# A change to a kernel

A Trainium2 kernel in raw Bass. Each change is traced through the code before it is run; then its result is given, and at the end why.

## The inputs

From the reference program:

~~~python
kernel_name = 'mk_flamingo_gated_d1_seqx_r4_5f485a'
~~~

The reference program's inputs, by name, type and shape:

~~~text
x: float32 [4, 512, 1024]
ctx_4096: float32 [4, 64, 1024]
g_xattn: float32 [1]
g_ffn: float32 [1]
L0_xattn_Wq: float32 [4096, 1024]
L0_xattn_Wk: float32 [1024, 1024]
L0_xattn_Wv: float32 [1024, 1024]
L0_xattn_Wd: float32 [1024, 4096]
L0_ffn_w_gate: float32 [512, 1024]
L0_ffn_s_wgate: float32 [512]
L0_ffn_w_up: float32 [512, 1024]
L0_ffn_s_wup: float32 [512]
L0_ffn_w_down: float32 [1024, 512]
L0_ffn_s_wdown: float32 [1024]
L0_ffn_inv_gate: float32 [1024]
L0_ffn_inv_up: float32 [1024]
L0_ffn_inv_inter: float32 [512]
~~~

## The kernel

This version passes the check below. Parts that the changes do not touch are left out, as marked.

~~~python
from contextlib import ExitStack
import numpy as np
import concourse.bass as bass
from concourse import mybir
F32 = mybir.dt.float32
F32R = mybir.dt.float32r
BF16 = mybir.dt.bfloat16
ACT = mybir.ActivationFunctionType
ALU = mybir.AluOpType
AX_X = mybir.AxisListType.X
P = 128
BATCH, SEQ, DIM = 4, 512, 1024
HEADS, KV_HEADS, HD, KEYS = 32, 8, 128, 64
FFN = 512
HALVES = 2
EC = DIM // P
FC = FFN // P
HTOK = BATCH * SEQ // HALVES
HTILES = HTOK // P
TILES = HALVES * HTILES
PTILES = SEQ // P
HKEYS = BATCH * KEYS // HALVES
PAIRS = HEADS // 2
UPP = HTILES // 2
GROUPS = KV_HEADS
UPG = 2 * UPP
UNITS = PAIRS * UPP
# ... lines 28 to 34 stand in the diff
MAGIC = 12582912.0
QMAX = 127.0
# ... lines 37 to 55 left out
def gated_block(nc, x, ctx_t, g_att, g_ffn, wq_t, wk_t, wv_t, wd_t, wg_t, wu_t, wo_t,
                s_gate, s_up, s_down, inv_gate, inv_up, inv_inter, consts, out):
    kv_dram = nc.dram_tensor("kv_scratch", (HALVES * GROUPS, P, 3, HKEYS), F32, kind="Internal").ap()
    x1_dram = nc.dram_tensor("x1_scratch", (TILES, P, DIM), F32, kind="Internal").ap()
    root = ExitStack()
    with root:
        def sem(name):
            return root.enter_context(nc.semaphore(name))
        def sb(stack, name, shape, dt):
            return stack.enter_context(nc.sbuf_tensor(name, [P] + shape, dt))
        cst = sb(root, "cst", [C_ATT], F32)
        eps = sb(root, "eps", [1], F32)
# ... lines 68 to 76 stand in the diff
        psum = root.enter_context(nc.psum_tensor("psum", [P, 8 * CH], F32))
# ... lines 78 to 94 stand in the diff
            with ExitStack() as over:
                xp_a = sb(over, "xp_a", [2, DIM], F32)
            vw_hi = sb(s, "vw_hi", [2, 2, DIM], F32R)
            with ExitStack() as over:
                xp_b = sb(over, "xp_b", [2, DIM], F32)
# ... lines 100 to 110 left out
            wq_st = sb(s, "wq_st", [2, CH], F32)
            wd_st = sb(s, "wd_st", [2, CH], F32)
            rot = sb(s, "rot", [2, CH], F32)
            red = sb(s, "red", [3, 4], F32)
# ... lines 115 to 125 stand in the diff
            uo = sb(s, "uo", [2, FFN], F32)
# ... lines 127 to 134 stand in the diff
            w_st = sb(s, "w_st", [3, EC * CH], F32)
            wg = sb(s, "wg", [EC, FFN], BF16)
            wu = sb(s, "wu", [EC, FFN], BF16)
            wo = sb(s, "wo", [FC, DIM], BF16)
            v_ig = sb(s, "v_ig", [DIM], F32)
            v_iu = sb(s, "v_iu", [DIM], F32)
            v_sd = sb(s, "v_sd", [DIM], F32)
# ... lines 142 to 158 stand in the diff
        wq_hi_done, wq_lo_done = sem("wq_hi_done"), sem("wq_lo_done")
        wd_hi_done, wd_lo_done = sem("wd_hi_done"), sem("wd_lo_done")
        k_in, v_in = sem("k_in"), sem("v_in")
        q_done, rope_mul, rope_done, qt_ps, qt_done = sem("q_done"), sem("rope_mul"), sem("rope_done"), sem("qt_ps"), sem("qt_done")
        s_done, mask_done, max_done, sub_done, exp_done = sem("s_done"), sem("mask_done"), sem("max_done"), sem("sub_done"), sem("exp_done")
        sum_done, rcp_done, p_done = sem("sum_done"), sem("rcp_done"), sem("p_done")
# ... lines 165 to 171 stand in the diff
        xb_in = [sem("xb_in0"), sem("xb_in1")]
        y_done, xg_done, xu_done = sem("y_done"), sem("xg_done"), sem("xu_done")
        amax_done, imax_done = sem("amax_done"), sem("imax_done")
        scale_done, inv_done, rg_done, ru_done = sem("scale_done"), sem("inv_done"), sem("rg_done"), sem("ru_done")
# ... lines 176 to 179 left out
        xi_done, iscale_done, iinv_done, ri_done = sem("xi_done"), sem("iscale_done"), sem("iinv_done"), sem("ri_done")
        ti_ps, qi_done, dn_ps = sem("ti_ps"), sem("qi_done"), sem("dn_ps")
        ogate_done, r_done, sum2_done = sem("ogate_done"), sem("r_done"), sem("sum2_done")
        out_store = [sem("out_store0"), sem("out_store1")]
# ... lines 184 to 195 stand in the diff
            return (xp_a if t < 4 else xp_b)[:, t % 2, :]
        def w_view(t):
            return t[:, :, :].rearrange("p b (c n) -> p b c n", n=256)
# ... lines 199 to 209 stand in the diff
                    sp.wait_ge(kv_hi_done, b - 1)
# ... lines 211 to 229 stand in the diff
                sp.dma_start(wq_st[:, k % 2, :], wq_t[0, :, k * CH:(k + 1) * CH]).then_inc(wq_in[k % 2], 16)
                sp.wait_ge(wd_hi_done, k - 1)
                sp.wait_ge(wd_lo_done, k - 1)
                sp.dma_start(wd_st[:, k % 2, :], wd_t[0, :, k * CH:(k + 1) * CH]).then_inc(wd_in[k % 2], 16)
# ... lines 234 to 253 left out
            for half in range(HALVES):
                with sp.Fori(0, GROUPS) as g:
                    for s in range(UPG):
# ... lines 257 to 261 left out
                            load_w(wd_st, wd_t, wd_hi_done, wd_lo_done, wd_in, pair, 2 * dt - 4, nxt)
                            load_w(wd_st, wd_t, wd_hi_done, wd_lo_done, wd_in, pair, 2 * dt - 3, nxt)
# ... lines 264 to 273 stand in the diff
                    for t in range(2, 6):
                        dst = xp_a if t < 4 else xp_b
                        sp.dma_start(dst[:, t % 2, :], x[HTILES + t, :, :]).then_inc(xl_in[t], 16)
                    for t in range(6, 8):
# ... lines 278 to 284 stand in the diff
            for w in (wq_in, wd_in):
                for k in range(2):
                    sp.wait_ge(w[k], 16 * 2 * (HALVES * PAIRS + 1))
            sp.wait_ge(wq_hi_done, 4 * (HALVES * PAIRS + 1))
# ... lines 289 to 305 stand in the diff
                        sp.wait_ge(y_done, i * 2 + (s + 1))
                        sp.dma_start(xa[:, s % 2, :], x1_dram[(i * 2 + (s + 2)) % TILES, :, :]).then_inc(xa_in[s % 2], 16)
                    if there(s - 2):
                        if there(s - 4):
                            sp.wait_ge(sum2_done, i * 2 + (s - 3))
                        sp.dma_start(xb[:, s % 2, :], x1_dram[i * 2 + (s - 2), :, :]).then_inc(xb_in[s % 2], 16)
# ... lines 312 to 318 stand in the diff
            for k in range(2):
                sp.wait_ge(xa_in[k], 16 * (TILES // 2 + 1))
                sp.wait_ge(out_store[k], 16 * (TILES // 2))
        @block.tensor
        def _(pe):
            def three(dst, a_hi, a_lo, b_hi, b_lo, start, stop):
# ... lines 325 to 334 stand in the diff
                    if m - 2 >= KVB:
                        pe.wait_ge(kv_out_lo, m - 1 - KVB)
                for j in range(2):
                    ins = pe.transpose(bank(2 + m % 2)[:, j * P:(j + 1) * P], kv_a[:, j * P:(j + 1) * P], ident)
                ins.then_inc(kv_tp, 1)
            for b in range(KVB):
                pe.wait_ge(kv_hi_done, b + 1)
                pe.wait_ge(kv_lo_done, b + 1)
# ... lines 343 to 348 stand in the diff
                    ins.then_inc(kv_ps, 1)
                    if m >= 1:
                        kv_turn(m - 1)
            kv_turn(2 * KVB - 1)
            for half in range(HALVES):
                for t in range(HTILES):
# ... lines 355 to 358 left out
                    for ec in range(EC):
                        ins = pe.transpose(bank(6 * (t % 2), 2)[:, ec * P:(ec + 1) * P],
# ... lines 361 to 364 left out
                def run(base, pair0, todo, there):
                    def queries(s, part):
# ... lines 367 to 376 left out
                        for ec in range(e0, e0 + 4):
                            ins = three(dst, xt_hi[:, ec, cols], xt_lo[:, ec, cols], w_view(wq_hi)[:, par, ec, :],
# ... lines 379 to 381 left out
                    def turn_queries(n):
                        pe.wait_ge(rope_done, base + (n + 1))
                        for j in range(4):
                            ins = pe.transpose(bank(T_BANK)[:, j * P:(j + 1) * P], rot[:, 0, j * P:(j + 1) * P], ident)
# ... lines 386 to 462 left out
            def ffn(i, todo, there):
                for s in todo:
# ... lines 465 to 476 left out
                    if there(s - 3):
                        pe.wait_ge(qi_clip, i * 2 + (s - 2))
                        for n in range(2):
                            for c in range(FC):
                                ins = pe.matmul(bank(6 + n), qi[:, (s - 3) % 2, c, :], wo[:, c, n * CH:(n + 1) * CH],
                                                start=(c == 0), stop=(c == FC - 1))
                        ins.then_inc(dn_ps, 1)
                    if there(s - 1):
# ... lines 485 to 487 left out
                        for ec in range(EC):
                            ins = pe.matmul(bank(5), qu[:, 1 - k, ec, :], wu[:, ec, :], start=(ec == 0), stop=(ec == EC - 1))
                        ins.then_inc(u_ps, 1)
                    if there(s):
                        pe.wait_ge(rg_done, i * 2 + (s + 1))
                        for ec in range(EC):
                            ins = pe.transpose(bank(0, 2)[:, ec * P:(ec + 1) * P], xg[:, k, ec * P:(ec + 1) * P], ident)
                        ins.then_inc(tg_ps, 1)
                    if there(s - 2):
# ... lines 497 to 499 left out
                        for c in range(FC):
                            ins = pe.transpose(bank(6)[:, c * P:(c + 1) * P], xi[:, k, c * P:(c + 1) * P], ident)
                        ins.then_inc(ti_ps, 1)
                    if there(s):
                        pe.wait_ge(ru_done, i * 2 + (s + 1))
                        for ec in range(EC):
                            ins = pe.transpose(bank(2, 2)[:, ec * P:(ec + 1) * P], xu[:, k, ec * P:(ec + 1) * P], ident)
                        ins.then_inc(tu_ps, 1)
            ffn(0, range(4), lambda n: n >= 0)
            with pe.Fori(2, TILES // 2) as i:
                ffn(i, range(2), lambda n: True)
# ... lines 511 to 520 stand in the diff
                act.wait_ge(kv_tp, m + 1)
                act.activation(k_all[:, g0:g0 + 2, cols] if m < KVB else v_all[:, 0, g0:g0 + 2, cols],
                               bank(2 + m % 2)[:, 0:KVC].rearrange("p (g k) -> p g k", g=2), ACT.Copy).then_inc(kv_out, 1)
# ... lines 524 to 526 left out
            def split_wd(k, count):
                act.wait_ge(wd_in[k % 2], count * 16)
                act.activation(wd_hi[:, k, :], wd_st[:, k % 2, :], ACT.Copy).then_inc(wd_hi_done, 1)
            for b in range(KVB):
                act.wait_ge(kv_in[b % 2], 16 * (b // 2 + 1))
# ... lines 532 to 556 stand in the diff
                        if n == 0 and hd == 0 and there(s - UPG):
                            act.wait_ge(o_ps, (base + (s - UPP)) * 4)
                        act.wait_ge(vw_ps, (pair0 + s // UPP) * 4 + (2 * n + hd + 1))
                        cols = slice(n * CH, (n + 1) * CH)
                        for bl in range(2):
                            rows = slice(64 * ((hd + bl) % 2), 64 * ((hd + bl) % 2) + 64)
                            act.activation(vw_hi[rows, par, bl, cols], bank(V_BANK + hd)[rows, :], ACT.Copy).then_inc(vw_hi_done, 1)
                    for s in todo:
                        par, dt = (s // UPP) % 2, s % UPP
                        nxt = pair0 + (s // UPP + 1)
                        if there(s) and dt < 2:
                            copy_values(s, 0)
                        if there(s):
                            if dt == 0 and there(s - UPP):
                                act.wait_ge(q_done, base + s)
                            split_wq(1 - par, dt, nxt * 2 + (dt // 2 + 1))
                        if there(s) and dt >= 2:
                            for k in (2 * dt - 4, 2 * dt - 3):
                                act.wait_ge(vw_ps, (pair0 + s // UPP) * 4 + (k + 1))
                                split_wd(k, nxt * 2 + (k // 2 + 1))
                        if there(s - 2):
                            act.wait_ge(pt_ps, base + (s - 1))
                            act.activation(pt_hi[:, s % 2, :, :], p_turned.rearrange("p (t n) -> p t n", t=2), ACT.Copy).then_inc(pt_hi_done, 1)
                        if there(s - 1):
                            act.wait_ge(qt_ps, base + s)
                            act.activation(q_t[:, :, :], bank(T_BANK).rearrange("p (j n) -> p j n", j=4), ACT.Copy).then_inc(qt_done, 1)
                        if there(s - 1):
                            act.wait_ge(sub_done, base + s)
# ... lines 585 to 601 stand in the diff
                               bias=shift2[:, bass.ds(n, 1)]).then_inc(y_done, 1)
            def ffn(i, todo, there):
                for s in todo:
                    k = s % 2
                    if there(s - 1):
                        act.wait_ge(tg_ps, i * 2 + s)
                        act.activation(qg[:, 1 - k, :, :].rearrange("p c n -> p (c n)"), bank(0, 2), ACT.Copy, bias=-MAGIC).then_inc(qg_done, 1)
                    if there(s - 3):
                        act.wait_ge(ti_ps, i * 2 + (s - 2))
                        act.activation(qi[:, (s - 3) % 2, :, :].rearrange("p c n -> p (c n)"), bank(6), ACT.Copy, bias=-MAGIC).then_inc(qi_done, 1)
                    if there(s - 1):
                        act.wait_ge(tu_ps, i * 2 + s)
                        act.activation(qu[:, 1 - k, :, :].rearrange("p c n -> p (c n)"), bank(2, 2), ACT.Copy, bias=-MAGIC).then_inc(qu_done, 1)
                    if there(s + 1):
                        if there(s - 1):
                            act.wait_ge(xu_done, i * 2 + s)
                            act.wait_ge(xg_done, i * 2 + s)
                        rows(i * 2 + (s + 1), 1 - k, i + (s + 1) // 2 + 1)
                    if there(s):
                        act.wait_ge(inv_done, i * 2 + (s + 1))
                        act.activation(xg[:, k, :], xg[:, k, :], ACT.Copy, scale=sc[:, k, 4:5], bias=MAGIC).then_inc(rg_done, 1)
                        act.activation(xu[:, k, :], xu[:, k, :], ACT.Copy, scale=sc[:, k, 5:6], bias=MAGIC).then_inc(ru_done, 1)
                    if there(s - 1):
                        act.wait_ge(go_done, i * 2 + s)
                        act.activation(sl[:, 1 - k, :], go[:, 1 - k, :], ACT.Silu).then_inc(sl_done, 1)
                    if there(s - 2):
                        act.wait_ge(iinv_done, i * 2 + (s - 1))
                        act.activation(xi[:, k, :], xi[:, k, :], ACT.Copy, scale=sc[:, k, 7:8], bias=MAGIC).then_inc(ri_done, 1)
                    if there(s) and s == 1 and not there(-1):
# ... lines 631 to 637 stand in the diff
        @block.gpsimd
# ... lines 639 to 646 stand in the diff
                lower(wq_lo[:, slot, cols], wq_st[:, k % 2, :], wq_hi[:, slot, cols], wq_lo_done)
            def split_wd(k, done):
                pool.wait_ge(wd_hi_done, done)
                lower(wd_lo[:, k, :], wd_st[:, k % 2, :], wd_hi[:, k, :], wd_lo_done)
# ... lines 651 to 653 left out
            for half in range(HALVES):
                def run(base, pair0, todo, there):
                    for s in todo:
                        par, dt = (s // UPP) % 2, s % UPP
                        if there(s - 1):
                            pool.wait_ge(rope_mul, base + s)
                            pool.tensor_tensor(rot[:, 0, :], rot[:, 0, :], rot[:, 1, :], ALU.add).then_inc(rope_done, 1)
                        if there(s):
                            split_wq(1 - par, dt, (pair0 + (s // UPP + 1)) * 4 + (dt + 1))
                        if there(s) and dt >= 2:
                            for k in (2 * dt - 4, 2 * dt - 3):
                                split_wd(k, (pair0 + (s // UPP + 1)) * 4 + (k + 1))
# ... lines 666 to 670 left out
            def ffn(i, todo, there):
                for s in todo:
                    k = s % 2
                    if there(s - 2):
                        pool.wait_ge(uo_done, i * 2 + (s - 1))
                        pool.wait_ge(sl_done, i * 2 + (s - 1))
                        pool.tensor_tensor(go[:, k, :], sl[:, k, :], uo[:, k, :], ALU.mult).then_inc(it_done, 1)
                    if there(s):
                        if there(s - 2):
                            pool.wait_ge(tu_ps, i * 2 + (s - 1))
                        pool.wait_ge(y_done, i * 2 + (s + 1))
                        pool.tensor_tensor(xu[:, k, :], yb[:, k, :], v_iu[:, :], ALU.mult).then_inc(xu_done, 1)
                    if there(s - 2):
                        pool.wait_ge(ib_done, i * 2 + (s - 1))
                        pool.tensor_tensor(xi[:, k, :], ib[:, k, :], v_ii[:, :], ALU.mult).then_inc(xi_done, 1)
                    if there(s - 4):
                        h = s % 2
                        pool.wait_ge(r_done, i * 2 + (s - 3))
                        pool.wait_ge(xb_in[h], (i + (s - 4) // 2) * 16 + 16)
                        pool.tensor_tensor(res[:, h, :], res[:, h, :], xb[:, h, :], ALU.add).then_inc(sum2_done, 1)
            ffn(0, range(4), lambda n: n >= 0)
            with pool.Fori(2, TILES // 2) as i:
                ffn(i, range(2), lambda n: True)
            ffn(0, range(TILES, TILES + 4), lambda n: n < TILES)
        @block.vector
        def _(dve):
# ... lines 697 to 708 stand in the diff
                if m >= KVB:
                    dve.tensor_copy(kv_a[:, :], bank(m % 2)[:, 0:KVC]).then_inc(kv_dve, 1)
                    return
                src, a, b = (v.rearrange("p (g d) -> p g d", g=2) for v in (bank(m % 2)[:, 0:KVC], kv_a[:, :], kv_b[:, :]))
# ... lines 713 to 720 stand in the diff
                g0, cols = 2 * (b % (KVB // 2)), slice(kt * P, (kt + 1) * P)
                dve.wait_ge(kv_out, m + 1)
                lower(v_all[:, 1, g0:g0 + 2, cols], bank(2 + m % 2)[:, 0:KVC].rearrange("p (g k) -> p g k", g=2),
                      v_all[:, 0, g0:g0 + 2, cols], kv_out_lo)
            def statistics(parts, src):
# ... lines 726 to 752 stand in the diff
                    if b >= 2:
                        dve.wait_ge(kv_ps, 2 * (b - 1))
                    lower(kv_lo[:, b % 2, :, :], kv_w[:, b % 2, :, :], kv_hi[:, b % 2, :, :], kv_lo_done)
                for m in (2 * b - 2, 2 * b - 1):
                    if m >= 0:
                        kv_rows(m)
# ... lines 759 to 778 stand in the diff
                    if half == 0:
                        if t >= 2:
                            dve.wait_ge(xt_ps, t - 1)
                        src = acc[:, t, :]
# ... lines 783 to 789 stand in the diff
                for t in range(HTILES):
                    dve.wait_ge(xt_hi_done, half * HTILES + t + 1)
                    lower(xt_lo[:, :, t * P:(t + 1) * P], bank(6 * (t % 2), 2).rearrange("p (c n) -> p c n", c=EC),
                          xt_hi[:, :, t * P:(t + 1) * P], xt_lo_done)
# ... lines 794 to 802 stand in the diff
                        cos = cst[:, C_COS + pt * HD:C_COS + (pt + 2) * HD].rearrange("p (t d) -> p t d", t=2)
                        sin = cst[:, C_SIN + pt * HD:C_SIN + (pt + 2) * HD].rearrange("p (t d) -> p t d", t=2)
                        dve.wait_ge(q_done, base + (n + 1))
# ... lines 806 to 809 left out
                        for a in range(2):
                            d, e = slice(64 * a, 64 * a + 64), slice(64 - 64 * a, 128 - 64 * a)
                            ins = dve.tensor_tensor(to[1][:, :, :, d], src[:, :, :, e],
# ... lines 813 to 835 left out
                    def add(n, c):
                        tile, cols = 2 * (n % UPP) + c // 2, slice((c % 2) * CH, (c % 2 + 1) * CH)
                        dve.wait_ge(o_ps, (base + n) * 4 + (c + 1))
                        src = bank(O_BANK + c % 2)
# ... lines 840 to 842 left out
                    def low_values(s, hd):
                        par, n = (s // UPP) % 2, s % UPP
                        cols = slice(n * CH, (n + 1) * CH)
                        for bl in range(2):
                            rows = slice(64 * ((hd + bl) % 2), 64 * ((hd + bl) % 2) + 64)
# ... lines 848 to 850 left out
                    for s in todo:
                        v = there(s) and s % UPP < 2
                        if there(s - 1):
# ... lines 854 to 859 stand in the diff
                        if there(s - 2):
                            dve.wait_ge(pt_hi_done, base + (s - 1))
                            lower(pt_lo[:, s % 2, :, :], p_turned.rearrange("p (t n) -> p t n", t=2), pt_hi[:, s % 2, :, :], pt_lo_done)
# ... lines 863 to 868 left out
                        if there(s - 2):
# ... lines 870 to 891 stand in the diff
            def greatest(top, src, done):
                dve.tensor_reduce(top, src, AX_X, ALU.max, apply_absolute_value=True).then_inc(done, 1)
            def clip(q, done):
                dve.tensor_scalar(q, q, QMAX, -QMAX, ALU.min, ALU.max).then_inc(done, 1)
            def ffn(i, todo, there):
                for s in todo:
# ... lines 898 to 936 left out
                    if there(s - 3):
# ... lines 938 to 942 left out
                        dve.scalar_tensor_tensor(out=res[:, h, :], in0=bank(6, 2), scalar=gscale[:, h:h + 1], in1=v_sd[:, :],
                                                 op0=ALU.mult, op1=ALU.mult).then_inc(r_done, 1)
                    if there(s - 2):
                        dve.tensor_tensor(gscale[:, k:k + 1], sc[:, k, 6:7], gates[:, 1:2], ALU.mult).then_inc(ogate_done, 1)
                    if there(s - 1):
# ... lines 948 to 954 stand in the diff
def kernel(x, ctx_4096, g_xattn, g_ffn, L0_xattn_Wq, L0_xattn_Wk, L0_xattn_Wv, L0_xattn_Wd, L0_ffn_w_gate, L0_ffn_s_wgate,
# ... lines 956 to 958 left out
    def rows(w, n):
# ... lines 960 to 979 left out
~~~

## The check

Each version is built for the chip and then run in the instruction-level simulator with its race detector on. The run must end, and the outputs must be finite and agree with the reference within bounds. A version can fail by a data race, a semaphore race, a deadlock, NaN or inf, wrong values, a read of memory that it has not written, or a refusal by the build. The simulator fills memory that was never written with NaN and refuses most reads of bytes that still belong to an earlier tile.

## Change 1, to the kernel above

~~~diff
--- before.py
+++ after.py
@@ -28,7 +28,6 @@
 CH = 512
 KVC = 256
 KVB = 2 * DIM // KVC
-SMALL = 3 * KVB + 12
 GAP = 18688 - 17408 - 1024 - 18
 SCALE = float(HD) ** -0.5
 EPS = 1e-5
@@ -68,9 +67,8 @@
         gates = sb(root, "gates", [2], F32)
         stat = sb(root, "stat", [2 * TILES, 6], F32)
         mv = sb(root, "mv", [TILES, 2], F32)
-        newton = sb(root, "newton", [3, TILES], F32)
+        newton = sb(root, "newton", [3, HTILES], F32)
         rstd1 = sb(root, "rstd1", [TILES], F32)
-        mean1 = sb(root, "mean1", [TILES], F32)
         rstd2 = sb(root, "rstd2", [TILES], F32)
         shift2 = sb(root, "shift2", [TILES], F32)
         ident = cst[:, C_ID:C_ID + P]
@@ -78,17 +76,17 @@
         def bank(b, n=1):
             return psum[:, b * CH:(b + n) * CH]
         with ExitStack() as s:
+            k_all = sb(s, "k_all", [GROUPS, BATCH * KEYS], F32)
+            v_all = sb(s, "v_all", [2, GROUPS, BATCH * KEYS], F32R)
             kcst = sb(s, "kcst", [C_ALL - C_ATT], F32)
+            kv_a = sb(s, "kv_a", [KVC], F32)
+            kv_b = sb(s, "kv_b", [KVC], F32)
             ctx = sb(s, "ctx", [EC, BATCH * KEYS], F32)
             ctx_hi = sb(s, "ctx_hi", [EC, BATCH * KEYS], F32R)
             ctx_lo = sb(s, "ctx_lo", [EC, BATCH * KEYS], F32R)
             kv_w = sb(s, "kv_w", [2, EC, KVC], F32)
             kv_hi = sb(s, "kv_hi", [2, EC, KVC], F32R)
             kv_lo = sb(s, "kv_lo", [2, EC, KVC], F32R)
-            kv_a = sb(s, "kv_a", [KVC], F32)
-            kv_b = sb(s, "kv_b", [KVC], F32)
-            k_all = sb(s, "k_all", [GROUPS, BATCH * KEYS], F32)
-            v_all = sb(s, "v_all", [2, GROUPS, BATCH * KEYS], F32R)
         with ExitStack() as s:
             pt_hi = sb(s, "pt_hi", [2, 2, P], F32R)
             pt_lo = sb(s, "pt_lo", [2, 2, P], F32R)
@@ -115,11 +113,8 @@
             xn = sb(s, "xn", [2, DIM], F32)
             acc = sb(s, "acc", [HTILES, DIM], F32)
         with ExitStack() as s:
-            xa = sb(s, "xa", [2, DIM], F32)
             xb = sb(s, "xb", [2, DIM], F32)
-            yb = sb(s, "yb", [2, DIM], BF16)
-            xg = sb(s, "xg", [2, DIM], F32)
-            xu = sb(s, "xu", [2, DIM], F32)
+            res = sb(s, "res", [2, DIM], F32)
             qg = sb(s, "qg", [2, EC, P], BF16)
             qu = sb(s, "qu", [2, EC, P], BF16)
             go = sb(s, "go", [2, FFN], F32)
@@ -127,8 +122,11 @@
             sl = sb(s, "sl", [2, FFN], F32)
             ib = sb(s, "ib", [2, FFN], BF16)
             qi = sb(s, "qi", [2, FC, P], BF16)
-            res = sb(s, "res", [2, DIM], F32)
             xi = sb(s, "xi", [2, FFN], F32)
+            xa = sb(s, "xa", [2, DIM], F32)
+            yb = sb(s, "yb", [2, DIM], BF16)
+            xg = sb(s, "xg", [2, DIM], F32)
+            xu = sb(s, "xu", [2, DIM], F32)
             sc = sb(s, "sc", [2, 8], F32)
             gscale = sb(s, "gscale", [2], F32)
             sb(s, "gap", [GAP], F32)
@@ -142,17 +140,20 @@
             v_ii = sb(s, "v_ii", [FFN], F32)
             v_sg = sb(s, "v_sg", [FFN], F32)
             v_su = sb(s, "v_su", [FFN], F32)
-        cst_in, kcst_in, ctx_in, gate_in = sem("cst_in"), sem("kcst_in"), sem("ctx_in"), sem("gate_in")
+        cst_in, kcst_in, gate_in = sem("cst_in"), sem("kcst_in"), sem("gate_in")
+        ctx_in = [sem("ctx_in0"), sem("ctx_in1")]
         kv_in = [sem("kv_in0"), sem("kv_in1")]
         eps_set, gate_done = sem("eps_set"), sem("gate_done")
-        ctx_hi_done, ctx_lo_done = sem("ctx_hi_done"), sem("ctx_lo_done")
+        ctx_hi_done = sem("ctx_hi_done")
+        ctx_lo_done = [sem("ctx_lo_done0"), sem("ctx_lo_done1")]
         kv_hi_done, kv_lo_done = sem("kv_hi_done"), sem("kv_lo_done")
         kv_ps, kv_dve, kv_tp, kv_out, kv_out_lo = sem("kv_ps"), sem("kv_dve"), sem("kv_tp"), sem("kv_out"), sem("kv_out_lo")
         kv_store = sem("kv_store")
         x_in = [sem(f"x_in{t}") for t in range(HTILES)]
-        xs_in = [sem("xs_in0"), sem("xs_in1")]
+        xs_in = sem("xs_in")
         xl_in = [sem(f"xl_in{t}") for t in range(HTILES)]
         part_done, stat_done, root_done, small_done, xn_done = sem("part_done"), sem("stat_done"), sem("root_done"), sem("small_done"), sem("xn_done")
+        norm2_done = sem("norm2_done")
         xt_ps, xt_hi_done, xt_lo_done = sem("xt_ps"), sem("xt_hi_done"), sem("xt_lo_done")
         wq_in = [sem("wq_in0"), sem("wq_in1")]
         wd_in = [sem("wd_in0"), sem("wd_in1")]
@@ -165,7 +166,7 @@
         pt_ps, pt_hi_done, pt_lo_done = sem("pt_ps"), sem("pt_hi_done"), sem("pt_lo_done")
         vw_ps, vw_hi_done, vw_lo_done = sem("vw_ps"), sem("vw_hi_done"), sem("vw_lo_done")
         o_ps, o_done = sem("o_ps"), sem("o_done")
-        x1_store = sem("x1_store")
+        x1_store = [sem(f"x1_store{t}") for t in range(HTILES)]
         fw_in = [sem("fw_in0"), sem("fw_in1"), sem("fw_in2")]
         fv_in, fw_done, wo_done = sem("fv_in"), sem("fw_done"), sem("wo_done")
         xa_in = [sem("xa_in0"), sem("xa_in1")]
@@ -184,12 +185,6 @@
         Q_BANK, T_BANK, S_BANK, O_BANK, V_BANK = 0, 2, 3, 4, 6
         scores = bank(S_BANK)[:, 0:2 * P]
         p_turned = bank(S_BANK)[:, 2 * P:4 * P]
-        stat_order = []
-        for b in range(KVB + 1):
-            stat_order += [b - 1] * (b >= 1) + [HTILES + b - 3] * (b >= 3)
-        stat_order += [TILES - 2, TILES - 1]
-        def taken(tile):
-            return stat_order.index(tile) + 1
         def rows_of(half, t):
             if half == 0 or t < 2 or t >= 6:
                 return xn[:, t % 2, :]
@@ -199,11 +194,10 @@
         block = root.enter_context(nc.Block())
         @block.sync
         def _(sp):
-            sp.dma_start(ctx[:, :, :], ctx_t).then_inc(ctx_in, 16)
-            def stat_rows(t):
-                if t >= 2:
-                    sp.wait_ge(part_done, taken(HTILES + t - 2))
-                sp.dma_start(xn[:, t % 2, :], x[HTILES + t, :, :]).then_inc(xs_in[t % 2], 16)
+            def load_ctx(c):
+                rows = slice(c * EC // 2, (c + 1) * EC // 2)
+                sp.dma_start(ctx[:, rows, :], ctx_t[:, rows, :]).then_inc(ctx_in[c], 16)
+            load_ctx(0)
             for b in range(KVB):
                 w, n = (wk_t, b) if b < KVB // 2 else (wv_t, b - KVB // 2)
                 if b >= 2:
@@ -211,19 +205,16 @@
                     sp.wait_ge(kv_lo_done, b - 1)
                 sp.dma_start(kv_w[:, b % 2, :, :], w[:, :, n * KVC:(n + 1) * KVC]).then_inc(kv_in[b % 2], 16)
                 if b == 0:
+                    load_ctx(1)
                     sp.dma_start(cst[:, :], consts[:, 0:C_ATT]).then_inc(cst_in, 16)
                     sp.dma_start(kcst[:, :], consts[:, C_ATT:C_ALL]).then_inc(kcst_in, 16)
                 if b == 1:
                     sp.dma_start(gates[:, 0:1], g_att.partition_broadcast(P)).then_inc(gate_in, 16)
                     sp.dma_start(gates[:, 1:2], g_ffn.partition_broadcast(P)).then_inc(gate_in, 16)
                 sp.dma_start(acc[:, b, :], x[b, :, :]).then_inc(x_in[b], 16)
-                if b >= 2:
-                    stat_rows(b - 2)
             for k in range(2):
                 sp.dma_start(wq_st[:, k, :], wq_t[0, :, k * CH:(k + 1) * CH]).then_inc(wq_in[k], 16)
                 sp.dma_start(wd_st[:, k, :], wd_t[0, :, k * CH:(k + 1) * CH]).then_inc(wd_in[k], 16)
-            stat_rows(6)
-            stat_rows(7)
             for k in range(2, 4):
                 sp.wait_ge(wq_hi_done, k - 1)
                 sp.wait_ge(wq_lo_done, k - 1)
@@ -264,10 +255,15 @@
                         if s == 0:
                             sp.wait_ge(vw_ps, g * 8 + (half * GROUPS * 8 + 2))
                             sp.dma_start(k_t[:, :], kv_dram[g + half * GROUPS, :, 0, :]).then_inc(k_in, 16)
+                        if half == 0 and s == 4:
+                            sp.wait_ge(xt_ps, HTILES)
+                            sp.wait_ge(part_done, g + HTILES)
+                            sp.dma_start(xn[:, 0, :], x[g + HTILES, :, :]).then_inc(xs_in, 16)
                         if s == 6:
                             sp.wait_ge(vw_ps, g * 8 + (half * GROUPS * 8 + 8))
                             load_v((g + (half * GROUPS + 1)) % (HALVES * GROUPS))
                 if half == 0:
+                    sp.wait_ge(part_done, TILES)
                     for t in range(2):
                         sp.dma_start(xn[:, t, :], x[HTILES + t, :, :]).then_inc(xl_in[t], 16)
                     sp.wait_ge(o_ps, (UNITS - UPP) * 4)
@@ -278,7 +274,7 @@
                         sp.wait_ge(xt_ps, HTILES + t - 5)
                         sp.dma_start(xn[:, t - 6, :], x[HTILES + t, :, :]).then_inc(xl_in[t], 16)
                     for t in range(HTILES):
-                        sp.wait_ge(x1_store, 16 * HTILES)
+                        sp.wait_ge(x1_store[t], 16)
                         sp.wait_ge(part_done, TILES + t + 1)
                         sp.dma_start(acc[:, t, :], x[HTILES + t, :, :]).then_inc(x_in[t], 16)
             sp.wait_ge(q_done, HALVES * UNITS)
@@ -289,17 +285,14 @@
             sp.wait_ge(wq_lo_done, 4 * (HALVES * PAIRS + 1))
             sp.wait_ge(wd_hi_done, 4 * (HALVES * PAIRS + 1))
             sp.wait_ge(wd_lo_done, 4 * (HALVES * PAIRS + 1))
+            for k in range(2):
+                sp.dma_start(xa[:, k, :], x1_dram[k, :, :]).then_inc(xa_in[k], 16)
             for n, w in enumerate((wg_t, wu_t)):
                 sp.dma_start(w_st[:, n, :], w).then_inc(fw_in[n], 16)
             sp.dma_start(w_st[:, 2, :], wo_t).then_inc(fw_in[2], 16)
             sp.wait_ge(qt_ps, HALVES * UNITS)
             for dst, src in ((v_ig, inv_gate), (v_iu, inv_up), (v_sd, s_down), (v_ii, inv_inter), (v_sg, s_gate), (v_su, s_up)):
                 sp.dma_start(dst[:, :], src.partition_broadcast(P)).then_inc(fv_in, 16)
-            sp.wait_ge(x1_store, TILES * 16)
-            sp.wait_ge(part_done, 2 * TILES)
-            sp.wait_ge(v_in, 32 * (HALVES * GROUPS + 1))
-            for k in range(2):
-                sp.dma_start(xa[:, k, :], x1_dram[k, :, :]).then_inc(xa_in[k], 16)
             def run(i, todo, there):
                 for s in todo:
                     if there(s):
@@ -312,7 +305,11 @@
                     if there(s - 3):
                         sp.wait_ge(sum2_done, i * 2 + (s - 2))
                         sp.dma_start(out[i * 2 + (s - 3), :, :], res[:, (s - 3) % 2, :]).then_inc(out_store[(s - 3) % 2], 16)
+            sp.wait_ge(o_ps, HALVES * UNITS * 4)
+            sp.wait_ge(v_in, 32 * (HALVES * GROUPS + 1))
             run(0, range(4), lambda n: n >= 0)
+            for t in range(HTILES):
+                sp.wait_ge(x1_store[t], 32)
             with sp.Fori(2, TILES // 2) as i:
                 run(i, range(2), lambda n: True)
             run(0, range(TILES, TILES + 3), lambda n: n < TILES)
@@ -325,10 +322,9 @@
                 pe.matmul(dst, a_hi, b_hi, start=start, stop=False)
                 pe.matmul(dst, a_hi, b_lo, start=False, stop=False)
                 return pe.matmul(dst, a_lo, b_hi, start=False, stop=stop)
-            pe.wait_ge(ctx_hi_done, 1)
-            pe.wait_ge(ctx_lo_done, 1)
-            pe.wait_ge(cst_in, 16)
             def kv_turn(m):
+                if m == 0:
+                    pe.wait_ge(cst_in, 16)
                 pe.wait_ge(kv_dve, m + 1)
                 if m >= 2:
                     pe.wait_ge(kv_out, m - 1)
@@ -343,6 +339,9 @@
                 for kt in range(2):
                     m = 2 * b + kt
                     for ec in range(EC):
+                        if m == 0 and ec % (EC // 2) == 0:
+                            pe.wait_ge(ctx_hi_done, 2 * ec // EC + 1)
+                            pe.wait_ge(ctx_lo_done[2 * ec // EC], 1)
                         cols = slice(kt * P, (kt + 1) * P)
                         ins = three(bank(m % 2)[:, 0:KVC], ctx_hi[:, ec, cols], ctx_lo[:, ec, cols],
                                     kv_hi[:, b % 2, ec, :], kv_lo[:, b % 2, ec, :], ec == 0, ec == EC - 1)
@@ -511,10 +510,11 @@
             ffn(0, range(TILES, TILES + 3), lambda n: n < TILES)
         @block.scalar
         def _(act):
-            act.wait_ge(gate_in, 32)
-            act.activation(gates[:, :], gates[:, :], ACT.Tanh).then_inc(gate_done, 1)
-            act.wait_ge(ctx_in, 16)
-            act.activation(ctx_hi[:, :, :], ctx[:, :, :], ACT.Copy).then_inc(ctx_hi_done, 1)
+            def split_ctx(c):
+                rows = slice(c * EC // 2, (c + 1) * EC // 2)
+                act.wait_ge(ctx_in[c], 16)
+                act.activation(ctx_hi[:, rows, :], ctx[:, rows, :], ACT.Copy).then_inc(ctx_hi_done, 1)
+            split_ctx(0)
             def kv_copy(m):
                 b, kt = m // 2, m % 2
                 g0, cols = 2 * (b % (KVB // 2)), slice(kt * P, (kt + 1) * P)
@@ -532,25 +532,30 @@
                 if b >= 2:
                     act.wait_ge(kv_ps, 2 * (b - 1))
                 act.activation(kv_hi[:, b % 2, :, :], kv_w[:, b % 2, :, :], ACT.Copy).then_inc(kv_hi_done, 1)
+                if b == 0:
+                    split_ctx(1)
                 if b >= 2:
                     kv_copy(2 * (b - 2))
                     kv_copy(2 * (b - 2) + 1)
             for m in range(2 * KVB - 4, 2 * KVB):
                 kv_copy(m)
+            act.wait_ge(eps_set, 1)
+            def root(n, half):
+                act.wait_ge(stat_done, HTILES * n)
+                act.activation(newton[:, 0, :], mv[:, half * HTILES:(half + 1) * HTILES, 1], ACT.Sqrt, bias=eps[:, 0:1]).then_inc(root_done, 1)
+            root(1, 0)
             for k in range(4):
                 split_wq(0, k, k // 2 + 1)
                 split_wd(k, k // 2 + 1)
-            act.wait_ge(eps_set, 1)
-            def root(n):
-                act.wait_ge(stat_done, TILES * n)
-                act.activation(newton[:, 0, :], mv[:, :, 1], ACT.Sqrt, bias=eps[:, 0:1]).then_inc(root_done, 1)
-            root(1)
-            act.wait_ge(kv_store, 16 * 6)
+            act.wait_ge(gate_in, 32)
+            act.activation(gates[:, :], gates[:, :], ACT.Tanh).then_inc(gate_done, 1)
             for half in range(HALVES):
                 for t in range(HTILES):
                     act.wait_ge(xt_ps, half * HTILES + t + 1)
                     act.activation(xt_hi[:, :, t * P:(t + 1) * P],
                                    bank(6 * (t % 2), 2).rearrange("p (c n) -> p c n", c=EC), ACT.Copy).then_inc(xt_hi_done, 1)
+                if half == 1:
+                    root(3, 0)
                 def run(base, pair0, todo, there):
                     def copy_values(s, hd):
                         par, n = (s // UPP) % 2, s % UPP
@@ -585,17 +590,22 @@
                             act.activation(prob[:, :, :], prob[:, :, :], ACT.Exp, scale=SCALE).then_inc(exp_done, 1)
                         if there(s) and dt < 2:
                             copy_values(s, 1)
+                        if s >= UNITS:
+                            store_rows(s - UNITS)
+                def store_rows(n):
+                    act.wait_ge(o_done, (half * UNITS + UNITS - UPP + n + 1) * 4)
+                    for t in (2 * n, 2 * n + 1):
+                        act.dma_start(x1_dram[half * HTILES + t, :, :], acc[:, t, :]).then_inc(x1_store[t], 16)
                 run(half * UNITS, half * PAIRS, range(UPG), lambda n: n >= 0)
                 with act.Fori(1, GROUPS) as g:
                     run(g * UPG + half * UNITS, g * 2 + half * PAIRS, range(UPG), lambda n: True)
+                if half == 0:
+                    root(2, 1)
                 run(half * UNITS, half * PAIRS, range(UNITS, UNITS + 3), lambda n: n < UNITS)
-                act.wait_ge(o_done, (half + 1) * UNITS * 4)
-                for t in range(HTILES):
-                    act.dma_start(x1_dram[half * HTILES + t, :, :], acc[:, t, :]).then_inc(x1_store, 16)
-            root(2)
+                store_rows(UPP - 1)
             act.wait_ge(fw_in[0], 16)
             act.activation(wg[:, :, :].rearrange("p c n -> p (c n)"), w_st[:, 0, :], ACT.Copy).then_inc(fw_done, 1)
-            act.wait_ge(small_done, SMALL)
+            act.wait_ge(norm2_done, 1)
             def rows(n, k, at):
                 act.wait_ge(xa_in[k], at * 16)
                 act.activation(yb[:, k, :], xa[:, k, :], ACT.Identity, scale=rstd2[:, bass.ds(n, 1)],
@@ -631,7 +641,10 @@
                         act.wait_ge(fw_in[2], 16)
                         act.activation(wo[:, :, :].rearrange("p c n -> p (c n)"), w_st[:, 2, :], ACT.Copy).then_inc(wo_done, 1)
             rows(0, 0, 1)
-            ffn(0, range(4), lambda n: n >= 0)
+            ffn(0, range(2), lambda n: n >= 0)
+            root(4, 1)
+            ffn(0, range(2, 4), lambda n: n >= 0)
+            act.wait_ge(norm2_done, 2)
             with act.Fori(2, TILES // 2 - 1) as i:
                 ffn(i, range(2), lambda n: True)
             ffn(0, range(TILES - 2, TILES + 3), lambda n: n < TILES)
@@ -639,8 +652,8 @@
         def _(pool):
             def lower(dst, full, hi, done):
                 pool.tensor_tensor(dst, full, hi.bitcast(F32), ALU.subtract).then_inc(done, 1)
-            pool.wait_ge(ctx_hi_done, 1)
-            lower(ctx_lo[:, :, :], ctx[:, :, :], ctx_hi[:, :, :], ctx_lo_done)
+            pool.wait_ge(ctx_hi_done, 2)
+            lower(ctx_lo[:, EC // 2:, :], ctx[:, EC // 2:, :], ctx_hi[:, EC // 2:, :], ctx_lo_done[1])
             def split_wq(slot, k, done):
                 pool.wait_ge(wq_hi_done, done)
                 cols = slice(k * CH, (k + 1) * CH)
@@ -697,12 +710,15 @@
             dve.memset(eps[:, 0:1], EPS).then_inc(eps_set, 1)
             def lower(dst, full, hi, done):
                 dve.tensor_tensor(dst, full, hi.bitcast(F32), ALU.subtract).then_inc(done, 1)
-            dve.wait_ge(kcst_in, 16)
+            dve.wait_ge(ctx_hi_done, 1)
+            lower(ctx_lo[:, 0:EC // 2, :], ctx[:, 0:EC // 2, :], ctx_hi[:, 0:EC // 2, :], ctx_lo_done[0])
             kcos = kcst[:, 0:HD].unsqueeze(1).broadcast_to([P, 2, HD])
             ksin = kcst[:, HD:2 * HD].unsqueeze(1).broadcast_to([P, 2, HD])
-            chain = 0
+            small = 0
             def kv_rows(m):
-                nonlocal chain
+                nonlocal small
+                if m == 0:
+                    dve.wait_ge(kcst_in, 16)
                 dve.wait_ge(kv_ps, m + 1)
                 if m >= 1:
                     dve.wait_ge(kv_tp, m)
@@ -713,8 +729,8 @@
                 dve.tensor_tensor(a, src, kcos, ALU.mult).then_inc(small_done, 1)
                 for d, e in ((slice(0, 64), slice(64, 128)), (slice(64, 128), slice(0, 64))):
                     dve.tensor_tensor(b[:, :, d], src[:, :, e], ksin[:, :, d], ALU.mult).then_inc(small_done, 1)
-                chain += 3
-                dve.wait_ge(small_done, chain)
+                small += 3
+                dve.wait_ge(small_done, small)
                 dve.tensor_tensor(kv_a[:, :], kv_a[:, :], kv_b[:, :], ALU.add).then_inc(kv_dve, 1)
             def kv_low(m):
                 b, kt = m // 2, m % 2
@@ -726,27 +742,30 @@
                 for n in range(2):
                     ins = dve.bn_stats(stat[:, 2 * parts + n, :], src[:, n * CH:(n + 1) * CH])
                 ins.then_inc(part_done, 1)
-            def aggregate(t):
-                dve.bn_aggr(mv[:, t, :], stat[:, 2 * t:2 * t + 2, :]).then_inc(stat_done, 1)
-            def reciprocal_root(n, done, at):
+            def aggregate(half, parts):
+                dve.wait_ge(part_done, parts)
+                for t in range(half * HTILES, (half + 1) * HTILES):
+                    dve.bn_aggr(mv[:, t, :], stat[:, 2 * t:2 * t + 2, :]).then_inc(stat_done, 1)
+            def reciprocal_root(n, half, done):
+                nonlocal small
                 dve.wait_ge(root_done, n)
                 dve.reciprocal(newton[:, 1, :], newton[:, 0, :]).then_inc(small_done, 1)
-                dve.wait_ge(small_done, at + 1)
+                dve.wait_ge(small_done, small + 1)
                 dve.tensor_tensor(newton[:, 2, :], newton[:, 1, :], newton[:, 1, :], ALU.mult).then_inc(small_done, 1)
-                dve.wait_ge(small_done, at + 2)
-                dve.scalar_tensor_tensor(out=newton[:, 2, :], in0=mv[:, :, 1], scalar=eps[:, 0:1], in1=newton[:, 2, :],
-                                         op0=ALU.add, op1=ALU.mult).then_inc(small_done, 1)
-                dve.wait_ge(small_done, at + 3)
+                dve.wait_ge(small_done, small + 2)
+                dve.scalar_tensor_tensor(out=newton[:, 2, :], in0=mv[:, half * HTILES:(half + 1) * HTILES, 1], scalar=eps[:, 0:1],
+                                         in1=newton[:, 2, :], op0=ALU.add, op1=ALU.mult).then_inc(small_done, 1)
+                dve.wait_ge(small_done, small + 3)
                 dve.tensor_scalar(newton[:, 2, :], newton[:, 2, :], -0.5, 1.5, ALU.mult, ALU.add).then_inc(small_done, 1)
-                dve.wait_ge(small_done, at + 4)
-                dve.tensor_tensor(done, newton[:, 1, :], newton[:, 2, :], ALU.mult).then_inc(small_done, 1)
-            def row_statistics(tile):
-                if tile < HTILES:
-                    dve.wait_ge(x_in[tile], 16)
-                    statistics(tile, acc[:, tile, :])
-                else:
-                    dve.wait_ge(xs_in[tile % 2], 16 * ((tile - HTILES) // 2 + 1))
-                    statistics(tile, xn[:, tile % 2, :])
+                dve.wait_ge(small_done, small + 4)
+                dve.tensor_tensor(done[:, half * HTILES:(half + 1) * HTILES], newton[:, 1, :], newton[:, 2, :], ALU.mult).then_inc(small_done, 1)
+                small += 5
+                dve.wait_ge(small_done, small)
+            def second_norm(n, half):
+                reciprocal_root(n, half, rstd2)
+                tiles = slice(half * HTILES, (half + 1) * HTILES)
+                dve.scalar_tensor_tensor(out=shift2[:, tiles], in0=mv[:, tiles, 0], scalar=-1.0, in1=rstd2[:, tiles],
+                                         op0=ALU.mult, op1=ALU.mult).then_inc(norm2_done, 1)
             for b in range(KVB + 1):
                 if b < KVB:
                     dve.wait_ge(kv_hi_done, b + 1)
@@ -759,20 +778,12 @@
                     if m - 2 >= KVB:
                         kv_low(m - 2)
                 if b >= 1:
-                    row_statistics(b - 1)
-                if b >= 3:
-                    row_statistics(HTILES + b - 3)
+                    dve.wait_ge(x_in[b - 1], 16)
+                    statistics(b - 1, acc[:, b - 1, :])
+            aggregate(0, HTILES)
             kv_low(2 * KVB - 2)
             kv_low(2 * KVB - 1)
-            row_statistics(TILES - 2)
-            row_statistics(TILES - 1)
-            dve.wait_ge(part_done, TILES)
-            for t in range(TILES):
-                aggregate(t)
-            dve.wait_ge(stat_done, TILES)
-            dve.tensor_copy(mean1[:, :], mv[:, :, 0]).then_inc(small_done, 1)
-            reciprocal_root(1, rstd1[:, :], 3 * KVB + 1)
-            dve.wait_ge(small_done, 3 * KVB + 6)
+            reciprocal_root(1, 0, rstd1)
             for half in range(HALVES):
                 def normalise(t):
                     tile = half * HTILES + t
@@ -783,7 +794,7 @@
                     else:
                         dve.wait_ge(xl_in[t], 16)
                         src = rows_of(half, t)
-                    dve.tensor_scalar(rows_of(half, t), src, mean1[:, tile:tile + 1], rstd1[:, tile:tile + 1],
+                    dve.tensor_scalar(rows_of(half, t), src, mv[:, tile, 0:1], rstd1[:, tile:tile + 1],
                                       ALU.subtract, ALU.mult).then_inc(xn_done, 1)
                 normalise(0)
                 normalise(1)
@@ -794,9 +805,9 @@
                     if t + 2 < HTILES:
                         normalise(t + 2)
                 if half == 1:
-                    for t in range(HTILES):
-                        statistics(t, acc[:, t, :])
-                def run(base, pair0, todo, there):
+                    aggregate(0, TILES + HTILES)
+                    second_norm(3, 0)
+                def run(base, pair0, todo, there, group):
                     def rope(n):
                         pt = 2 * (n % 2)
                         src = bank(Q_BANK + n % 2).rearrange("p (t h d) -> p t h d", t=2, h=2)
@@ -854,6 +865,9 @@
                             rope(s - 1)
                         if there(s - 2):
                             softmax_b(s - 2)
+                        new_rows = half == 0 and there(s) and s % UPG == 12
+                        if new_rows:
+                            dve.wait_ge(xs_in, group * 16 + 16)
                         if there(s - 3):
                             add(s - 3, 1)
                             add(s - 3, 2)
@@ -870,22 +884,24 @@
                             add(s - 2, 0)
                         if v:
                             low_values(s, 1)
-                run(half * UNITS, half * PAIRS, range(UPG), lambda n: n >= 0)
+                        if new_rows:
+                            for n in range(2):
+                                ins = dve.bn_stats(stat[:, bass.ds(group * 2 + (2 * HTILES + n), 1), :], xn[:, 0, n * CH:(n + 1) * CH])
+                            ins.then_inc(part_done, 1)
+                        if s >= UNITS:
+                            new_statistics(s - UNITS)
+                def new_statistics(n):
+                    dve.wait_ge(o_done, (half * UNITS + UNITS - UPP + n + 1) * 4)
+                    for t in (2 * n, 2 * n + 1):
+                        statistics(half * HTILES + t, acc[:, t, :])
+                run(half * UNITS, half * PAIRS, range(UPG), lambda n: n >= 0, 0)
                 with dve.Fori(1, GROUPS) as g:
-                    run(g * UPG + half * UNITS, g * 2 + half * PAIRS, range(UPG), lambda n: True)
-                run(half * UNITS, half * PAIRS, range(UNITS, UNITS + 3), lambda n: n < UNITS)
-            dve.wait_ge(o_done, HALVES * UNITS * 4)
-            for t in range(HTILES):
-                statistics(HTILES + t, acc[:, t, :])
-            dve.wait_ge(part_done, 2 * TILES)
-            for t in range(TILES):
-                aggregate(t)
-            at = 3 * KVB + 6
-            dve.wait_ge(stat_done, 2 * TILES)
-            reciprocal_root(2, rstd2[:, :], at)
-            dve.wait_ge(small_done, at + 5)
-            dve.scalar_tensor_tensor(out=shift2[:, :], in0=mv[:, :, 0], scalar=-1.0, in1=rstd2[:, :],
-                                     op0=ALU.mult, op1=ALU.mult).then_inc(small_done, 1)
+                    run(g * UPG + half * UNITS, g * 2 + half * PAIRS, range(UPG), lambda n: True, g)
+                if half == 0:
+                    aggregate(1, TILES)
+                    reciprocal_root(2, 1, rstd1)
+                run(half * UNITS, half * PAIRS, range(UNITS, UNITS + 3), lambda n: n < UNITS, 0)
+                new_statistics(UPP - 1)
             dve.wait_ge(fw_in[1], 16)
             dve.tensor_copy(wu[:, :, :].rearrange("p c n -> p (c n)"), w_st[:, 1, :]).then_inc(fw_done, 1)
             dve.wait_ge(fv_in, 16 * 6)
@@ -948,7 +964,10 @@
                         dve.wait_ge(u_ps, i * 2 + s)
                         dve.scalar_tensor_tensor(out=uo[:, 1 - k, :], in0=bank(5), scalar=sc[:, 1 - k, 3:4], in1=v_su[:, :],
                                                  op0=ALU.mult, op1=ALU.mult).then_inc(uo_done, 1)
-            ffn(0, range(4), lambda n: n >= 0)
+            ffn(0, range(2), lambda n: n >= 0)
+            aggregate(1, 2 * TILES)
+            second_norm(4, 1)
+            ffn(0, range(2, 4), lambda n: n >= 0)
             with dve.Fori(2, TILES // 2) as i:
                 ffn(i, range(2), lambda n: True)
             ffn(0, range(TILES, TILES + 3), lambda n: n < TILES)
~~~

### Trace

1. The hunks in order:
- Constants: `SMALL` goes; `newton` shrinks to `[3, HTILES]`; `mean1` goes.
- Scope 1: `k_all`, `v_all`, `kv_a`, `kv_b` move forward.
- Third scope: `xb`, `res` first; `xa`, `yb`, `xg`, `xu` after `xi`.
- Semaphores: `ctx_in` and `ctx_lo_done` become pairs, `xs_in` becomes single, `norm2_done` is new, `x1_store` becomes eight.
- `stat_order` and `taken` go.
- SP: context loaded in halves; `stat_rows` removed; one `xn[:, 0, :]` load per group in half 0; `xa` loads earlier; per-tile `x1_store` waits.
- PE: context waits per half; `cst_in` wait inside `kv_turn(0)`.
- ACT: `split_ctx`, later Tanh, `root(n, half)` four times, `kv_store` wait removed, `store_rows`.
- Pool: lowers only the second context half.
- DVE: lowers the first half; `small` counter; per-half `aggregate`, `reciprocal_root`, `second_norm`; `new_rows` and `new_statistics` in the attention run.

2. Constants by hand. `HTOK` = 4*512/2 = 1024, `HTILES` = 8, `TILES` = 16, `UPP` = 4, `UPG` = 8, `PAIRS` = 16, `UNITS` = 64, `GROUPS` = 8, `KVB` = 8. Eight groups of eight units give 64, which agrees with `UNITS`.

3. Context split. ACT performs `split_ctx(0)`, the first `kv_hi`, then `split_ctx(1)`, so `ctx_hi_done` reaches 1 and 2. DVE waits for 1 and raises `ctx_lo_done[0]`; Pool waits for 2 and raises `ctx_lo_done[1]`. PE at m = 0 waits at ec = 0 for (1, `[0]`) and at ec = 4, where `2 * ec // EC` = 1, for (2, `[1]`). Every half is written before it is read and no wait runs in a circle. This closes.

4. `cst_in`: the first reader of `ident` in the key/value phase is the transpose in `kv_turn(0)`, which now waits 16 first. `kcst_in` is awaited in `kv_rows(0)` before `kcos` is used. This closes.

5. `small_done`: `kv_rows` adds 3 for each m < 8, giving 24. `reciprocal_root` waits for `small + 1` through `small + 4`, adds 5 and waits for the total: 29, 34, 39, 44. The removed `SMALL` was 36 = 24 + 1 + 5 + 5 + 1, so no unseen increment exists. This closes.

6. `stat_done`: each `aggregate` adds 8. ACT's `root(1, 0)`, `root(2, 1)`, `root(3, 0)`, `root(4, 1)` wait for 8, 16, 24, 32, in DVE's order of halves 0, 1, 0, 1. `newton[:, 0, :]` is rewritten only after a later aggregate, which DVE issues after waiting for its chain of reads. These counts agree, provided each `aggregate` is reached.

7. `part_done` is what `aggregate` waits on. In the DVE key/value loop, b = 1 to 8 runs `statistics(b - 1, ...)`, so the count is 8. `aggregate(0, HTILES)` waits for 8 and passes. The second call, `aggregate(1, TILES)` in half 0, waits for 16, so eight increments must come from the half 0 attention loop.

8. SP in that loop, at s == 4: `sp.wait_ge(xt_ps, HTILES)`, `sp.wait_ge(part_done, g + HTILES)`, then the load of `xn[:, 0, :]` that raises `xs_in`. At g = 0 the wait is for 8 and passes. PE's transposes out of `xn` are finished by `xt_ps` = 8, so the overwrite is ordered. At g = 1 the wait is for 9, at g = 7 for 15. Which instruction makes the 9?

9. DVE's only candidate inside the loop is the block under `new_rows`, defined as `half == 0 and there(s) and s % UPG == 12`. With `UPG` = 8, `s % UPG` lies in 0 to 7. The prologue runs `range(UPG)`, s = 0 to 7; the `Fori` body runs the same; the tail runs s = 64, 65, 66, with remainders 0, 1, 2 and `there(s)` false. The condition is never true, so neither the `xs_in` wait nor the two `bn_stats` are emitted. Could `UPG` be 16? Only with `HTILES` = 16, which contradicts 1024/128; SP's own `for s in range(UPG)` with its s == 6 load of the next group and its `g * 8` counts also fit eight units.

10. Could another increment reach 9? `new_statistics` runs only for `s >= UNITS`, in the tail, and its last call follows the tail. Both come after `aggregate(1, TILES)` in DVE's program order. The half 1 statistics are later still. So `part_done` stays at 8. SP stops at g = 1, s = 4, on the wait for 9. DVE, even if it ran all its groups, stops at `dve.wait_ge(part_done, 16)`. The increments that could release them sit behind DVE's own wait: a standstill on every schedule.

11. Does SP's stall hold other engines? The later weight loads and the `k_t` and `v` loads are all in SP's stream, so PE starves as well. Nothing SP does not issue can raise `part_done`.

12. Earlier possible faults: the removed `act.wait_ge(kv_store, 16 * 6)`. `k_all` now takes words 0 to 2047 and `v_all` words 2048 to 6143 of the shared region. Scope 2 starts with `pt_hi`, `pt_lo` (1024 words) and `vw_hi` (words 1024 to 5119). ACT writes `vw_hi` only after `vw_ps`, which needs value data loaded back from `kv_dram`. SP's wait for the stores before that load stands among left-out lines, so this is not settled on the page, but the DRAM read depended on such a wait already. No printed line shows a race here.

13. Third-scope placement: `xb`, `res`, `qg`, `qu`, `go`, `uo`, `sl`, `ib`, `qi`, `xi` take 8192*2 + 4096*5 + 2048*2 + 4096 = 45056 bytes, so `xa` starts there. What lies beneath it is in left-out lines 100 to 110. SP waits for all of `q_done` before the load, but this point is in any case past the stall.

14. `x1_store[t]` receives 16 per half. The reload of `acc` waits for 16, and the tail of SP waits for 32 before the `Fori`. Tiles 0 to 5 read earlier belong to half 0. This closes.

15. Weighing: the certain fault is the unreachable `s % UPG == 12`. SP's wait for `part_done` = 9 and DVE's wait for 16 have no producer that can run. The key/value phase before it checks out on the printed lines. The forecast is a hang in half 0's attention loop, in group 1, before any output is stored.

Verdict before the run: it deadlocks (chance of passing: 2 in 100).

### Result

The version deadlocked.

~~~text
DeadlockException: Deadlock detected!
simulate(): machine quiescent with 9 timeline(s) still parked — deadlock:
  Core 0: DVE waits for ACT, ACT waits for SP, SP waits for DVE.
  The program has branches, so an instruction said to be still to come may never run.
  Core 0: DVE is stuck at I-6651 (TensorTensor, kernel.py:712): pt_hi_done (Sem170) is 11 and must be >= 12. ACT I-4869 (Activation, kernel.py:584) adds 1 on each pass of its loop, and ACT is stuck in that loop at I-4975; 25 more instructions would add to it.
  Core 0: ACT is stuck at I-4975 (Activation, kernel.py:526): wq_in1 (Sem147) is 128 and must be >= 144. SP I-150 (DMACopy, kernel.py:243) adds 16 on each pass of its loop, and SP is stuck in that loop at I-7859; 7 more instructions would add to it.
  Core 0: SP is stuck at I-7859 (FusedRegOps, just before kernel.py:261): part_done (Sem137) is 8 and must be >= 9. DVE I-6813 (BNStats, kernel.py:743) would add 1, but comes 87 instructions after I-6651, where DVE is stuck; 15 more instructions would add to it.
  Core 0: PL is stuck at I-5702 (TensorTensor, kernel.py:654): wq_hi_done (Sem150) is 17 and must be >= 18. ACT I-4865 (Activation, kernel.py:526) adds 1 on each pass of its loop, and ACT is stuck in that loop at I-4975; 23 more instructions wo
~~~

## Trying a fix

Steps 7 to 10 found it: SP's `part_done` is 8, must be 9. The named BNStats, line 743, sits in `statistics`, past DVE's loop; `s % UPG == 12` never emits the loop's own increment. The block needs a reachable step after SP's step 4: 6. The Pool entry is cut.

~~~diff
--- before.py
+++ after.py
@@ -866,5 +866,5 @@
                         if there(s - 2):
                             softmax_b(s - 2)
-                        new_rows = half == 0 and there(s) and s % UPG == 12
+                        new_rows = half == 0 and there(s) and s % UPG == 6
                         if new_rows:
                             dve.wait_ge(xs_in, group * 16 + 16)
~~~

Step 6 occurs once in the prologue and once in each of seven loop passes, so `part_done` climbs from 8 to 16, and `xs_in` reaches 16 times the group count. SP issues the load at its step 4, which should need nothing from DVE's step 6 or later. No buffer or semaphore is added. The risk lies in what the hang hid: the third scope's early `xa` load over left-out tensors and the second normalisation's counts. Chance of passing: 88 in 100.

The patched version passed the check.

The run confirms that a reachable condition supplies the missing increments; the patched version was not run on a chip. The patch cures the fault and gives up no part of the change. The forecast's "should need nothing from DVE's step 6 or later" holds within one group at most: from g = 1 on, SP's wait needs step 6 of the group before. It also leans on left-out waits of SP.

## Why change 1 failed

The rule comes from the code: a semaphore wait needs an increment that can execute, and one under a Python condition exists only where that condition is true when the program is built.

Before the change, `stat_rows` loaded these rows in the key/value phase and, from its third tile on, waited for `taken(...)`, a position in `stat_order`. DVE's `row_statistics` calls, under bounds on `b` or none, were emitted for every tile in that order.

A chip would hang too; the hang page of the Trainium skill names unsatisfiable waits as a cause.

The trace in hindsight. The forecast was right, by the real cause. Step 9 decided it, and steps 8 and 10 gave the count that the message prints. Step 10 foresaw that DVE, if it ran on, would stop at its wait for 16; the run shows it stuck earlier, on `pt_hi_done`, through ACT, the route step 11 indicated through SP's unissued loads.

Step 7 is true: the eight increments must come from the half 0 attention loop, and step 10 shows that `new_statistics` follows the wait. Step 11 is false in its last sentence, "Nothing SP does not issue can raise `part_done`": the only instructions that raise it are DVE's `bn_stats`, and the ones in `new_statistics` are placed behind DVE's own wait. Steps 12 and 13 rested on left-out lines and stay unsettled by this failure; the patched version keeps both placements and passes in the simulator.

To carry over. When a wait counts on an increment that sits under a build-time test, evaluate the test over the values that the code passes. Check that it comes true often enough, and that no increment the wait counts sits behind the wait itself. For a modulo test, check first that the tested remainder can occur at all.
